# A change to a kernel

A Trainium2 kernel in raw Bass. Each change is traced through the code before it is run; then its result is given, and at the end why.

## The inputs

From the reference program:

~~~python
kernel_name = 'mk_adaln_attn_ffn_d1_seqx_r4_2ea6de'
~~~

The reference program's inputs, by name, type and shape:

~~~text
x: float32 [8, 256, 1024]
itok_B_0_23: int32 [8]
itok_B_3_7: int32 [8]
L0_cond_W: float32 [1024, 1024]
L0_cond_b: float32 [1024]
L0_cond_lora_As: float32 [32, 1024, 16]
L0_cond_lora_Bs: float32 [32, 16, 1024]
L0_attn_w_q: float32 [1024, 1024]
L0_attn_w_k: float32 [1024, 256]
L0_attn_w_v: float32 [1024, 256]
L0_attn_w_o: float32 [1024, 1024]
L0_cond2_weight: float32 [8, 1024, 1024]
L0_ffn_router_w: float32 [4, 1024]
L0_ffn_A: float32 [4, 16, 1024]
L0_ffn_B: float32 [4, 1024, 16]
~~~

## The kernel

This version passes the check below. Parts that the changes do not touch are left out, as marked.

~~~python
from contextlib import ExitStack
import numpy as np
import concourse.bass as bass
from concourse import mybir
P = 128
B, T, D = 8, 256, 1024
KT = D // P
H, G, HD = 32, 8, 32
HG = H // G
NKV = G * HD
NQKV = D + 2 * NKV
R = 16
LORA_SCALE = 2.0
E = 4
ER = E * R
EC = ER + E
FFN_SCALE = 4.0
T2 = 2 * T
PAIRS = B // 2
ATT_SCALE = float(HD) ** -0.5
F32 = mybir.dt.float32
F32R = mybir.dt.float32r
I32 = mybir.dt.int32
ACT = mybir.ActivationFunctionType
ALU = mybir.AluOpType
AX = mybir.AxisListType
BLOCKS = ["k0", "q0", "q1", "q2", "v0", "v1", "q3", "k1", "q4", "q5", "q6", "q7"]
NB = len(BLOCKS)
CHUNKS = 3
CB = NB // CHUNKS
# ... lines 31 to 33 left out
def f(ap):
    return ap.bitcast(F32)
BASE = 16512
WQ = BASE
SMALL = WQ + NB * 2 * D * 4
R0 = SMALL + 1024
R1 = R0 + 32768
R2 = R1 + 22528
class Stage:
    pass
def placer(nc):
    def at(name, shape, dt, offset):
        return nc.alloc_sbuf_tensor_at(name, shape, dt, offset=offset)
    return at
def fold_stage(nc, sem, at, ctx, wq, id_sb, idx_sb, ones, W, Wqkv, bias, lora_BT, ident, idx, idx2_sb, idx2,
# ... lines 49 to 60 left out
    psF = ctx.enter_context(nc.psum_tensor("psF", [P, 8, 512], F32))
# ... lines 62 to 76 left out
    def by_batch(ap):
        return ap.rearrange("p k b r -> p b k r")
    def bank(j, m):
        return (m + 2 * j) % 8
    def sync(sp, ahead):
        def load_q(j, k):
            sp.dma_start(q_raw[:, k], Wqkv[k * P:(k + 1) * P, j * 512:(j + 1) * 512]).then_inc(q_landed[k], 16)
        for k in range(KT):
            load_q(0, k)
            sp.dma_start(w_raw[:, k], W[k * P:(k + 1) * P]).then_inc(w_landed[k], 16)
            if k == 0:
                sp.dma_start(idx_sb[:], idx).then_inc(idx_landed, 16)
                sp.dma_start(idx2_sb[:], idx2).then_inc(idx_landed, 16)
            if k == 1:
                sp.dma_start(id_sb[:], ident).then_inc(id_landed, 16)
                sp.dma_start(bias_sb[:], bias).then_inc(bias_landed, 16)
        for j in range(CHUNKS):
            if j + 1 < CHUNKS:
                sp.wait_ge(acc_done, 2 * KT * (j + 1))
                for k in range(KT):
                    sp.wait_ge(b_used, KT * j + k + 1)
                    load_q(j + 1, k)
            else:
                ahead(sp)
            cols = slice(j * 512, (j + 1) * 512)
            sp.wait_ge(bp_done, j + 1)
            for part in range(2):
                sp.dma_start(b_scratch[part, :, cols], f(bp[:, part])).then_inc(bp_stored, 16)
            sp.wait_ge(brow_done, j + 1)
            sp.dma_start(bb_scratch[:, cols], f(brow[:])).then_inc(brow_stored, 16)
    def gpsimd(pool):
        pool.memset(ones[:], 1.0).then_inc(ones_set, 1)
        pool.wait_ge(idx_landed, 32)
        for b in range(B):
            slot = pool.value_load(idx_sb[0:1, b:b + 1], min_val=0, max_val=31)
            pool.dma_start(bt_raw[:, b], lora_BT[bass.ds(slot, 1)].rearrange("s p k r -> p (s k) r")
                           ).then_inc(bt_landed, 16)
    def scalar(act, ahead):
        def split_q(j, k):
            act.wait_ge(q_landed[k], 16 * (j + 1))
            nc.scalar.activation(q_hi[:, k], q_raw[:, k], ACT.Copy).then_inc(q_hi_done, 1)
        for k in range(KT):
            split_q(0, k)
            act.wait_ge(w_landed[k], 16)
            nc.scalar.activation(w_hi[:, k], w_raw[:, k], ACT.Copy).then_inc(w_hi_done, 1)
        act.wait_ge(bt_landed, 16 * B)
        nc.scalar.activation(by_batch(bt_hi[:]), bt_raw[:], ACT.Copy).then_inc(bt_hi_done, 1)
        for j in range(CHUNKS):
            if j == CHUNKS - 1:
                ahead(act, False)
            for m in range(KT):
                act.wait_ge(tile_done, KT * j + m + 1)
                nc.scalar.activation(wq[:, CB * j:CB * (j + 1), 0, m * P:(m + 1) * P],
                                     psF[:, bank(j, m)].rearrange("p (u c) -> p u c", u=CB),
                                     ACT.Copy).then_inc(tile_hi, 1)
            if j + 1 < CHUNKS:
                for k in range(KT):
                    split_q(j + 1, k)
            else:
                ahead(act, True)
            act.wait_ge(b_used, KT * (j + 1))
            if j:
                act.wait_ge(bp_stored, 32 * j)
            nc.scalar.activation(bp[:, 0], psF[:, bank(j, 0)], ACT.Copy).then_inc(bp_hi_done, 1)
            act.wait_ge(bias_done, j + 1)
            nc.scalar.activation(brow[:], psF[0:2, bank(j, 1)], ACT.Copy).then_inc(brow_hi_done, 1)
    def vector(dve, ahead):
        def split_q(j, k):
            dve.wait_ge(q_hi_done, KT * j + k + 1)
            dve.tensor_tensor(q_lo[:, k], q_raw[:, k], f(q_hi[:, k]), ALU.subtract).then_inc(q_lo_done, 1)
        def accumulate(j):
            if j:
                dve.wait_ge(brow_stored, 16 * j)
            else:
                dve.wait_ge(bias_landed, 16)
            for k in range(KT):
                dve.wait_ge(q_lo_done, KT * j + k + 1)
                for part, q in enumerate((q_hi, q_lo)):
                    n = 2 * (KT * j + k) + part
                    if k == 0 and part == 0:
                        dve.tensor_scalar(acc[:], f(q[:, k]), bias_sb[:, k:k + 1], None, ALU.mult).then_inc(acc_done, 1)
                    else:
                        dve.wait_ge(acc_done, n)
                        dve.scalar_tensor_tensor(acc[:], f(q[:, k]), bias_sb[:, k:k + 1], acc[:],
                                                 ALU.mult, ALU.add).then_inc(acc_done, 1)
        for k in range(KT):
            split_q(0, k)
            dve.wait_ge(w_hi_done, k + 1)
            dve.tensor_tensor(w_lo[:, k], w_raw[:, k], f(w_hi[:, k]), ALU.subtract).then_inc(w_lo_done, 1)
        dve.wait_ge(bt_hi_done, 1)
        dve.tensor_tensor(by_batch(bt_lo[:]), bt_raw[:], by_batch(f(bt_hi[:])), ALU.subtract).then_inc(bt_lo_done, 1)
        dve.wait_ge(id_landed, 16)
        for j in range(CHUNKS):
            accumulate(j)
            if j == CHUNKS - 1:
                ahead(dve, False)
            for m in range(KT):
                dve.wait_ge(tile_hi, KT * j + m + 1)
                units, cols = slice(CB * j, CB * (j + 1)), slice(m * P, (m + 1) * P)
                dve.tensor_tensor(wq[:, units, 1, cols], psF[:, bank(j, m)].rearrange("p (u c) -> p u c", u=CB),
                                  f(wq[:, units, 0, cols]), ALU.subtract).then_inc(tile_lo, 1)
            if j + 1 < CHUNKS:
                for k in range(KT):
                    split_q(j + 1, k)
            else:
                ahead(dve, True)
            dve.wait_ge(bp_hi_done, j + 1)
            dve.tensor_tensor(bp[:, 1], psF[:, bank(j, 0)], f(bp[:, 0]), ALU.subtract).then_inc(bp_done, 1)
            dve.wait_ge(brow_hi_done, j + 1)
            dve.scalar_tensor_tensor(brow[:], f(brow[:]), id_sb[0:2, 1:2], psF[0:2, bank(j, 1)],
                                     ALU.mult, ALU.subtract).then_inc(brow_done, 1)
    def tensor(pe):
        for j in range(CHUNKS):
            for k in range(KT):
                if j == 0:
                    pe.wait_ge(w_lo_done, k + 1)
                pe.wait_ge(q_lo_done, KT * j + k + 1)
                for m in range(KT):
                    if j and k == 0:
                        if m < 6:
                            pe.wait_ge(tile_lo, KT * (j - 1) + m + 3)
                        elif m == 6:
                            pe.wait_ge(bp_done, j)
                        else:
                            pe.wait_ge(brow_done, j)
                    for i, (w, q) in enumerate(((w_hi, q_hi), (w_hi, q_lo), (w_lo, q_hi))):
                        mm = pe.matmul(psF[:, bank(j, m)], w[:, k, m * P:(m + 1) * P], q[:, k],
                                       start=(k == 0 and i == 0), stop=(k == KT - 1 and i == 2))
                    if k == KT - 1:
                        mm.then_inc(tile_done, 1)
                if j == CHUNKS - 1 and k < KT - 1:
                    mm.then_inc(w_used, 1)
            if j == 0:
                pe.wait_ge(bt_lo_done, 1)
            pe.wait_ge(tile_lo, KT * j + 1)
            for k in range(KT):
                for i, (b, q) in enumerate(((bt_hi, q_hi), (bt_hi, q_lo), (bt_lo, q_hi))):
                    mm = pe.matmul(psF[:, bank(j, 0)], b[:, k].rearrange("p b r -> p (b r)"), q[:, k],
                                   start=(k == 0 and i == 0), stop=(k == KT - 1 and i == 2))
                mm.then_inc(b_used, 1)
            if j == 0:
                pe.wait_ge(ones_set, 1)
            pe.wait_ge(tile_lo, KT * j + 2)
            pe.wait_ge(acc_done, 2 * KT * (j + 1))
            pe.matmul(psF[0:2, bank(j, 1)], ones[:, 0:2], acc[:], start=True, stop=True).then_inc(bias_done, 1)
    st.sync, st.gpsimd, st.scalar, st.vector, st.tensor = sync, gpsimd, scalar, vector, tensor
    return st
WORK = [
    (["v0"], ["q1:0-4"]),
    (["q1:4-8"], ["v1"]),
    (["v2"], ["q2:0-4"]),
    (["q2:4-8"], ["v3"]),
    (["q3:0-4"], ["q3:4-6"]),
    (["q3:6-8", "k1:0-2"], ["k1:2-4"]),
    (["k1:4-8"], ["q4:0-2"]),
    (["q4:2-8"], ["q5:0-2"]),
    (["q5:2-5"], ["q5:5-6"]),
    (["q5:6-8", "q6:0-1"], ["q6:1-2"]),
    (["q6:2-5"], ["q6:5-6"]),
    (["q6:6-8", "q7:0-1"], ["q7:1-2"]),
    (["q7:2-5"], ["q7:5-6"]),
    (["q7:6-8"], []),
    (["+u", "+k0:0-5"], ["+k0:5-8", "+q0:0-1"]),
    (["+q0:1-8"], []),
]
SEQ = ["u", "k0", "q0", "v0", "q1", "v1", "v2", "q2", "v3", "q3", "k1", "q4", "q5", "q6", "q7"]
NS = len(SEQ)
SEQ_DVE = [u for u in SEQ if u[0] != "v"]
ND = len(SEQ_DVE)
STEPS = 2 * G
N = PAIRS * STEPS
def work(n, part):
    for w in WORK[n % STEPS][part] if n < N else []:
        p = n // STEPS + (w[0] == "+")
        u, _, ks = w.lstrip("+").partition(":")
        first, end = (int(v) for v in ks.split("-")) if ks else (0, KT)
        if p < PAIRS:
            yield p, u, first, end
def finished(n, part):
    return [(p, u) for p, u, _, end in work(n, part) if end == KT]
def unit(p, u):
    return NS * p + SEQ.index(u)
def dve_unit(p, u):
    return ND * p + SEQ_DVE.index(u)
def attend_stage(nc, sem, at, ctx, wq, id_sb, idx_sb, ones, nmax, nmax_parts, before, ahead, xT, lora_A, b_scratch,
                 bb_scratch, oT):
    KK = 2
    TILES = 4
    st = Stage()
    x = at("x_hl", [P, KT, 2, T2], F32R, R0)
    x_raw = at("x_raw", [P, 4, T2], F32, R1)
    a_stack = at("a_stack", [P, 2, KT, 4 * R], F32R, R1 + 8192)
    u_t = at("u_t", [32, T2], F32, R1 + 12288)
    a_raw = at("a_raw", [P, 2, KT, R], F32, R1 + 12288)
    u_stack = at("u_stack", [98, T2], F32R, R1 + 14336)
    b_stack = at("b_stack", [98, NQKV], F32R, R1 + 16384)
    k_stack = at("k_stack", [98, 2, G, T], F32R, R2)
    q_stack = at("q_stack", [98, 2, 2, HG, T], F32R, R2 + 16384)
    probs = at("probs", [P, 2, KK, HG * T], F32, R2 + 32768)
    v_sb = at("v_sb", [P, 2, KK, G, HD], F32, R2 + 49152)
    nmax_rows = at("nmax_rows", [16, 2, P], F32, R2 + 53248)
    o_sb = at("o_sb", [P, 2, T], F32, R2 + 54272)
    rden = at("rden", [P, T], F32, R2 + 56320)
    psP = ctx.enter_context(nc.psum_tensor("psP", [P, 2, 512], F32))
    psS = ctx.enter_context(nc.psum_tensor("psS", [P, 2, 512], F32))
    psT = ctx.enter_context(nc.psum_tensor("psT", [P, 2, 512], F32))
    psO = ctx.enter_context(nc.psum_tensor("psO", [P, 2, T], F32))
    psM = ctx.enter_context(nc.psum_tensor("psM", [P, 512], F32))
# ... lines 285 to 289 left out
    proj_done, proj_act, proj_dve = sem("proj_done"), sem("proj_act"), sem("proj_dve")
    half_hi = sem("half_hi")
    k_dup = [sem(f"k_dup{j}") for j in range(2)]
    q_dup = [sem(f"q_dup{j}") for j in range(2)]
    s_done, s_max = sem("s_done"), sem("s_max")
    nmax_hi, nmax_lo = sem("nmax_hi"), sem("nmax_lo")
    turned, rows_done, rows_landed = sem("turned"), sem("rows_done"), sem("rows_landed")
    st_done, exp_done = sem("st_done"), sem("exp_done")
    pv_done, rden_done, o_copied = sem("pv_done"), sem("rden_done"), sem("o_copied")
    o_stored = [sem(f"o_stored{i}") for i in range(2)]
    st.proj_done, st.proj_act, st.proj_dve, st.s_max = proj_done, proj_act, proj_dve, s_max
    st.exp_done, st.pv_done, st.o_copied, st.o_stored = exp_done, pv_done, o_copied, o_stored
    def both(ap):
        return ap.rearrange("p (b t) -> p b t", b=2)
    def where(n):
        s = n % STEPS
        return n // STEPS, s // 2, s % 2, (s // 2) % 2
    def bank(p, u):
        return unit(p, u) % 2
    def load_x(sp, p, k):
        sp.dma_start(both(x_raw[:, k % 4]), xT[2 * p:2 * p + 2, :, k].rearrange("b p t -> p b t")
                     ).then_inc(x_landed[k % 4], 16)
    def split_x_hi(act, p, k):
        act.wait_ge(x_landed[k % 4], 16 * (2 * p + k // 4 + 1))
        if p:
            act.wait_ge(x_used, KT * (p - 1) + k + 1)
        elif k < KT - 1:
            act.wait_ge(before.w_used, k + 1)
        else:
            act.wait_ge(before.tile_done, CHUNKS * KT)
        nc.scalar.activation(x[:, k, 0], x_raw[:, k % 4], ACT.Copy).then_inc(x_hi_done, 1)
    def split_x_lo(dve, p, k):
        dve.wait_ge(x_hi_done, KT * p + k + 1)
        dve.tensor_tensor(x[:, k, 1], x_raw[:, k % 4], f(x[:, k, 0]), ALU.subtract).then_inc(x_lo_done, 1)
    def split_a_hi(act, p):
        act.wait_ge(a_landed, 32 * (p + 1))
        if p == 0:
            act.wait_ge(filled, 1)
        for c in range(2):
            ins = nc.scalar.activation(a_stack[:, c, :, c * R:(c + 1) * R], a_raw[:, c], ACT.Copy)
        ins.then_inc(a_hi_done, 1)
    def split_a_lo(dve, p):
        dve.wait_ge(a_hi_done, p + 1)
        for c in range(2):
            ins = dve.tensor_tensor(a_stack[:, c, :, (2 + c) * R:(3 + c) * R], a_raw[:, c],
                                    f(a_stack[:, c, :, c * R:(c + 1) * R]), ALU.subtract)
        ins.then_inc(a_lo_done, 1)
# ... lines 337 to 342 left out
    def ahead_scalar(act, last):
        for k in [KT - 1] if last else range(KT - 1):
            split_x_hi(act, 0, k)
        if not last:
            split_a_hi(act, 0)
    def ahead_vector(dve, last):
        for k in [KT - 1] if last else range(KT - 1):
            split_x_lo(dve, 0, k)
        if not last:
            split_a_lo(dve, 0)
    def sync(sp):
        def load_b(p):
            if p:
                sp.wait_ge(proj_done, unit(p, "u"))
            for part, row in ((0, 0), (1, 32), (0, 64)):
                sp.dma_start(f(b_stack[row:row + 32]), b_scratch[part, 32 * p:32 * p + 32]).then_inc(b_landed, 16)
            sp.dma_start(f(b_stack[96:98]), bb_scratch).then_inc(b_landed, 16)
        def double(p, u):
            j = int(u[1:] or 0)
            if u[0] in "qk":
                sp.wait_ge(proj_act, unit(p, u) + 1)
            if u[0] == "q":
                sp.dma_start(f(q_stack[64:96, j % 2]), f(q_stack[0:32, j % 2])).then_inc(q_dup[j % 2], 16)
            elif u[0] == "k":
                sp.dma_start(f(k_stack[32:64, :, 4 * j:4 * j + 4]),
                             f(k_stack[0:32, :, 4 * j:4 * j + 4])).then_inc(k_dup[j], 16)
        def step(n):
            p, g, c, slot = where(n)
            s = n % STEPS
            for part in range(2):
                for unit_ in finished(n, part):
                    double(*unit_)
            if n < N:
                sp.wait_ge(rows_done, n + 1)
                for part in range(2):
                    sp.dma_start(f(q_stack[96 + part:97 + part, slot, c].rearrange("p h t -> p (h t)")),
                                 nmax_rows[8 * part:8 * part + 8, n % 2]).then_inc(rows_landed, 16)
            if n >= 2:
                po, go, co, _ = where(n - 2)
                sp.wait_ge(o_copied, n - 1)
                sp.dma_start(oT[2 * po + co, :, go], o_sb[:, n % 2]).then_inc(o_stored[n % 2], 16)
            if n < N and p + 1 < PAIRS:
                if s == 2:
                    for k in range(4):
                        sp.wait_ge(x_lo_done, KT * p + k + 5)
                        load_x(sp, p + 1, k)
                if s == 12:
                    for k in range(4, KT):
                        sp.wait_ge(x_lo_done, KT * (p + 1) + k - 3)
                        load_x(sp, p + 1, k)
                if s == 13:
                    load_b(p + 1)
            ahead.sync(sp, n)
        sp.wait_ge(before.bp_stored, 32 * CHUNKS)
        sp.wait_ge(before.brow_stored, 16 * CHUNKS)
        load_b(0)
        for u in ("k0", "q0"):
            double(0, u)
        for n in range(N + 2):
            step(n)
    def gpsimd(pool):
        def load_a(p):
            for c in range(2):
                slot = pool.value_load(idx_sb[0:1, 2 * p + c:2 * p + c + 1], min_val=0, max_val=31)
                pool.dma_start(a_raw[:, c], lora_A[bass.ds(slot, 1)].rearrange("s p k r -> p (s k) r")
                               ).then_inc(a_landed, 16)
        pool.wait_ge(before.w_used, 6)
        load_a(0)
        pool.memset(f(a_stack[:]), 0.0).then_inc(filled, 1)
        pool.wait_ge(filled, 1)
        pool.memset(f(u_stack[96:98]), -1.0).then_inc(filled, 1)
        pool.wait_ge(filled, 2)
        pool.wait_ge(before.bias_done, CHUNKS)
        pool.memset(f(k_stack[96:98]), 1.0).then_inc(filled, 1)
        for p in range(1, PAIRS):
            pool.wait_ge(u_lo_done, p)
            load_a(p)
        ahead.gpsimd(pool)
    def scalar(act):
        def copy_u(p):
            act.wait_ge(proj_done, unit(p, "u") + 1)
            nc.scalar.activation(u_t[:], psP[32:64, bank(p, "u")], ACT.Copy).then_inc(proj_act, 1)
            act.wait_ge(proj_dve, dve_unit(p, "u") + 1)
            nc.scalar.activation(u_stack[0:32], u_t[:], ACT.Copy, scale=LORA_SCALE).then_inc(u_hi_done, 1)
            act.wait_ge(u_hi_done, p + 1)
            nc.scalar.activation(u_stack[32:64], f(u_stack[0:32]), ACT.Copy).then_inc(u_dup_done, 1)
        def copy_heads(p, u, to):
            act.wait_ge(proj_done, unit(p, u) + 1)
            for h in range(HG):
                ins = nc.scalar.activation(to(h), both(psP[32 * h:32 * h + 32, bank(p, u)]), ACT.Copy)
                if h == 1:
                    ins.then_inc(half_hi, 1)
            ins.then_inc(proj_act, 1)
        def copy_k(p, j):
            if p:
                act.wait_ge(st_done, TILES * (STEPS * (p - 1) + 8 * (j + 1)))
            copy_heads(p, f"k{j}", lambda i: k_stack[0:32, :, 4 * j + i])
        def copy_q(p, g):
            read_by = STEPS * p + 2 * g - 3
            if read_by >= 0:
                act.wait_ge(st_done, TILES * (read_by + 1))
            copy_heads(p, f"q{g}", lambda h: q_stack[0:32, g % 2, :, h])
        def copy_v(p, t):
            c = t // 2
            act.wait_ge(proj_done, unit(p, f"v{t}") + 1)
            if p:
                act.wait_ge(pv_done, STEPS * p + c - 1)
            nc.scalar.activation(v_sb[:, c, t % 2], psP[:, bank(p, f"v{t}"), 0:NKV].rearrange("p (g d) -> p g d", g=G),
                                 ACT.Copy).then_inc(proj_act, 1)
        def evacuate(p, u):
            if u == "u":
                copy_u(p)
            else:
                {"k": copy_k, "q": copy_q, "v": copy_v}[u[0]](p, int(u[1]))
        def exp(n, i):
            act.wait_ge(st_done, TILES * n + i + 1)
            if i == 0 and n >= 2:
                act.wait_ge(pv_done, n - 1)
            nc.scalar.activation(probs[:, n % 2, i % 2, (i // 2) * 512:(i // 2 + 1) * 512], psT[:, i % 2],
                                 ACT.Exp, scale=ATT_SCALE).then_inc(exp_done, 1)
        def step(n):
            p, s = n // STEPS, n % STEPS
            for unit_ in finished(n, 0):
                if unit_[1] == "u":
                    evacuate(*unit_)
            if 1 <= n <= N:
                exp(n - 1, 0)
                exp(n - 1, 1)
            if s == 13 and p + 1 < PAIRS:
                for k in range(4, KT):
                    split_x_hi(act, p + 1, k)
            for unit_ in finished(n, 0):
                if unit_[1] != "u":
                    evacuate(*unit_)
            for unit_ in finished(n, 1):
                if unit_[1][0] == "v":
                    evacuate(*unit_)
            if 1 <= n <= N:
                exp(n - 1, 2)
                exp(n - 1, 3)
            if n < N:
                act.wait_ge(turned, n + 1)
                nc.scalar.activation(nmax_rows[:, n % 2], psM[0:16, 0:P], ACT.Copy).then_inc(rows_done, 1)
            for unit_ in finished(n, 1):
                if unit_[1][0] != "v":
                    evacuate(*unit_)
            if n < N and p + 1 < PAIRS:
                if s == 8:
                    split_a_hi(act, p + 1)
                if s == 12:
                    for k in range(4):
                        split_x_hi(act, p + 1, k)
            ahead.scalar(act, n)
        act.wait_ge(filled, 3)
        for u in ("u", "k0", "q0"):
            evacuate(0, u)
        for n in range(N + 2):
            step(n)
    def vector(dve):
        def lows(p, u, to, hi):
            for h in range(HG):
                if h == 0:
                    dve.wait_ge(half_hi, 10 * p + [v for v in SEQ if v[0] in "qk"].index(u) + 1)
                if h == 2:
                    dve.wait_ge(proj_act, unit(p, u) + 1)
                ins = dve.tensor_tensor(to(h), both(psP[32 * h:32 * h + 32, bank(p, u)]), f(hi(h)), ALU.subtract)
            ins.then_inc(proj_dve, 1)
        def evacuate(p, u):
            j = int(u[1:] or 0)
            if u == "u":
                dve.wait_ge(proj_act, unit(p, "u") + 1)
                dve.tensor_tensor(u_t[:], psP[0:32, bank(p, "u")], u_t[:], ALU.add).then_inc(proj_dve, 1)
                dve.wait_ge(u_hi_done, p + 1)
                dve.scalar_tensor_tensor(u_stack[64:96], u_t[:], LORA_SCALE, f(u_stack[0:32]),
                                         ALU.mult, ALU.subtract).then_inc(u_lo_done, 1)
            elif u[0] == "k":
                lows(p, u, lambda i: k_stack[64:96, :, 4 * j + i], lambda i: k_stack[0:32, :, 4 * j + i])
            elif u[0] == "q":
                lows(p, u, lambda h: q_stack[32:64, j % 2, :, h], lambda h: q_stack[0:32, j % 2, :, h])
        def maxima(n, i):
            hp, qt = i // 2, i % 2
            dve.wait_ge(s_done, TILES * n + i + 1)
            dve.tensor_reduce(nmax[:, n % 2, 2 * hp:2 * hp + 2, qt], psS[:, i % 2].rearrange("p (h k) -> p h k", h=2),
                              AX.X, ALU.max, negate=True).then_inc(s_max, 1)
        def split_maxima(n):
            flat = nmax[:, n % 2].rearrange("p h q -> p (h q)")
            dve.wait_ge(s_max, TILES * (n + 1))
            dve.tensor_copy(nmax_parts[:, n % 2, 0:8], flat).then_inc(nmax_hi, 1)
            dve.wait_ge(nmax_hi, n + 1)
            dve.tensor_tensor(nmax_parts[:, n % 2, 8:16], flat, f(nmax_parts[:, n % 2, 0:8]),
                              ALU.subtract).then_inc(nmax_lo, 1)
        def normalise(n):
            dve.wait_ge(pv_done, n + 1)
            dve.reciprocal(rden[:], psO[:, 1]).then_inc(rden_done, 1)
            if n >= 2:
                dve.wait_ge(o_stored[n % 2], 16 * (n // 2))
            dve.wait_ge(rden_done, n + 1)
            dve.tensor_tensor(o_sb[:, n % 2], psO[:, 0], rden[:], ALU.mult).then_inc(o_copied, 1)
        def step(n):
            p, s = n // STEPS, n % STEPS
            if n < N:
                maxima(n, 0)
                maxima(n, 1)
            for unit_ in finished(n, 0):
                if unit_[1] == "u":
                    evacuate(*unit_)
            if n < N:
                maxima(n, 2)
                maxima(n, 3)
                split_maxima(n)
            if s == 13 and p + 1 < PAIRS:
                for k in range(4, KT):
                    split_x_lo(dve, p + 1, k)
            for unit_ in finished(n, 0):
                if unit_[1] != "u":
                    evacuate(*unit_)
            if n >= 2:
                normalise(n - 2)
            for unit_ in finished(n, 1):
                evacuate(*unit_)
            if n < N and p + 1 < PAIRS:
                if s == 8:
                    split_a_lo(dve, p + 1)
                if s == 12:
                    for k in range(4):
                        split_x_lo(dve, p + 1, k)
            ahead.vector(dve, n)
        dve.wait_ge(filled, 3)
        for u in ("u", "k0", "q0"):
            evacuate(0, u)
        for n in range(N + 2):
            step(n)
    def tensor(pe):
        def free(p, u):
            i = unit(p, u) - 2
            if i >= 0:
                pe.wait_ge(proj_act, i + 1)
                q, v = i // NS, SEQ[i % NS]
                if v in SEQ_DVE:
                    pe.wait_ge(proj_dve, dve_unit(q, v) + 1)
            else:
                pe.wait_ge(before.tile_lo, CHUNKS * KT)
        def project_u(p):
            free(p, "u")
            pe.wait_ge(a_lo_done, p + 1)
            out = psP[0:64, bank(p, "u")]
            for c in range(2):
                cols = slice(c * T, (c + 1) * T)
                for k in range(KT):
                    if c == 0:
                        pe.wait_ge(x_lo_done, KT * p + k + 1)
                    if k == 0:
                        pe.matmul(out[:, cols], a_stack[:, c, k], x[:, k, 0, cols], start=True, stop=False)
                    pe.matmul(out[0:32, cols], a_stack[:, c, k, 0:32], x[:, k, 1, cols], start=False, stop=False,
                              skip_group_check=True)
                    if k:
                        mm = pe.matmul(out[:, cols], a_stack[:, c, k], x[:, k, 0, cols], start=False,
                                       stop=(k == KT - 1))
            mm.then_inc(proj_done, 1)
        def low_rank_ready(p):
            pe.wait_ge(b_landed, 64 * (p + 1))
            pe.wait_ge(u_dup_done, p + 1)
            pe.wait_ge(u_lo_done, p + 1)
        def project(p, u, first, end):
            if first == 0:
                free(p, u)
            i = BLOCKS.index(u)
            out = psP[:, bank(p, u)]
            for k in range(first, end):
                for n_, (w, part) in enumerate(((0, 0), (0, 1), (1, 0))):
                    mm = pe.matmul(out, wq[:, i, w, k * P:(k + 1) * P], x[:, k, part],
                                   start=(k == 0 and n_ == 0), stop=False)
                if u == "q7":
                    mm.then_inc(x_used, 1)
            if end == KT:
                if u == "k0":
                    low_rank_ready(p)
                pe.matmul(out, b_stack[:, i * P:(i + 1) * P], u_stack[:], start=False, stop=True).then_inc(proj_done, 1)
        def project_v(p, t):
# ... lines 622 to 628 left out
            pe.matmul(out, u_stack[:, toks], b_stack[:, i * P:(i + 2) * P], start=False, stop=True).then_inc(proj_done, 1)
        def run_work(n, part):
            for p, u, first, end in work(n, part):
                if u == "u":
                    project_u(p)
                elif u[0] == "v":
                    project_v(p, int(u[1]))
                else:
                    project(p, u, first, end)
        def scores(n, i):
            p, g, c, slot = where(n)
            hp, qt = i // 2, i % 2
            if i == 0:
                if n == 0:
                    pe.wait_ge(filled, 3)
                pe.wait_ge(proj_dve, dve_unit(p, f"q{g}") + 1)
                pe.wait_ge(q_dup[slot], 16 * (4 * p + g // 2 + 1))
                if g % 4 == 0:
                    pe.wait_ge(k_dup[g // 4], 16 * (p + 1))
            if n or i >= 2:
                pe.wait_ge(s_max, TILES * n + i - 1)
            for j in range(2):
                mm = pe.matmul(psS[:, i % 2, j * T:(j + 1) * T], q_stack[0:96, slot, c, 2 * hp + j, qt * P:(qt + 1) * P],
                               k_stack[0:96, c, g], start=True, stop=True)
            mm.then_inc(s_done, 1)
        def scores_t(n, i):
            p, g, c, slot = where(n)
            hp, kt = i // 2, i % 2
            if i == 0:
                pe.wait_ge(rows_landed, 32 * (n + 1))
            if n or i >= 2:
                pe.wait_ge(exp_done, TILES * n + i - 1)
            pe.matmul(psT[:, kt], k_stack[0:98, c, g, kt * P:(kt + 1) * P],
                      q_stack[0:98, slot, c, 2 * hp:2 * hp + 2].rearrange("p h t -> p (h t)"),
                      start=True, stop=True).then_inc(st_done, 1)
        def outputs(n):
            p, g, c, _ = where(n)
            pe.wait_ge(exp_done, TILES * (n + 1))
            if n:
                pe.wait_ge(o_copied, n)
            if g == 0:
                pe.wait_ge(proj_act, unit(p, f"v{2 * c + 1}") + 1)
            for half in range(2):
                for kt in range(KK):
                    for h in range(HG):
                        mm = pe.matmul(psO[HD * h:HD * h + HD, half], ones[:] if half else v_sb[:, c, kt, g],
                                       probs[:, n % 2, kt, h * T:(h + 1) * T], start=(kt == 0), stop=(kt == KK - 1))
            mm.then_inc(pv_done, 1)
        def turn(n):
            pe.wait_ge(nmax_lo, n + 1)
            pe.transpose(psM[0:16, 0:P], f(nmax_parts[:, n % 2]), id_sb[:]).then_inc(turned, 1)
        def step(n):
            for part in range(2):
                if n < N:
                    scores(n, 2 * part)
                    scores(n, 2 * part + 1)
                run_work(n, part)
                if 1 <= n <= N:
                    scores_t(n - 1, 2 * part)
                    scores_t(n - 1, 2 * part + 1)
            if n >= 2:
                outputs(n - 2)
            if n < N:
                turn(n)
        project_u(0)
        project(0, "k0", 0, KT)
        project(0, "q0", 0, KT)
        for n in range(N + 2):
            step(n)
    st.ahead_sync, st.ahead_scalar, st.ahead_vector = ahead_sync, ahead_scalar, ahead_vector
    st.sync, st.gpsimd, st.scalar, st.vector, st.tensor = sync, gpsimd, scalar, vector, tensor
    return st
def finish_stage(nc, sem, at, ctx, wq, id_sb, idx_sb, before, ahead, xT, oT, Wo, cond2, RA, ffn_B, outT):
    RAW, SPLIT = 4, 2
    ROWS_AT = [[0], [1], [2], [3], [4], [5], [6, 7], []]
    YT = KT // 2
    CH = 16
# ... lines 706 to 723 left out
    psW = ctx.enter_context(nc.psum_tensor("psW", [P, 2, 512], F32))
    psG = ctx.enter_context(nc.psum_tensor("psG", [P, 2, 512], F32))
    psY = ctx.enter_context(nc.psum_tensor("psY", [P, 2, 512], F32))
    psX = ctx.enter_context(nc.psum_tensor("psX", [P, 2, 512], F32))
# ... lines 728 to 745 left out
    stored = sem("stored")
    def o_part(c, part):
        return wq[:, 8 + 2 * c + part].rearrange("p w (k t) -> p (w k) t", t=T)
    def o_land(c):
        return o_raw[:, c, 1]
    def load_o(sp, n):
        if n >= 2:
            sp.wait_ge(wo_done, KT * (n - 1))
        sp.dma_start(o_land(n % 2), oT[n]).then_inc(o_landed, 16)
    def ahead_sync(sp, n):
        if n == N - 3:
            sp.wait_ge(before.proj_done, PAIRS * NS)
            for k in range(KT):
                sp.dma_start(wo_raw[:, k, 1], Wo[k * P:(k + 1) * P]).then_inc(wo_landed[k], 16)
            sp.dma_start(ra_raw[:], RA).then_inc(const_landed, 16)
            for i in range(2):
                sp.wait_ge(before.o_stored[i], 16 * G)
            load_o(sp, 0)
    def load_x(sp, n):
        sp.dma_start(x_sb[:, n % 2], xT[n]).then_inc(x_landed[n % 2], 16)
    def sync(sp):
        def store(n):
            sp.wait_ge(y_added, YT * (n + 1))
            sp.dma_start(outT[n], x_sb[:, n % 2]).then_inc(stored, 16)
        sp.wait_ge(before.pv_done, N)
        sp.wait_ge(before.o_copied, N)
        load_x(sp, 0)
        load_x(sp, 1)
        for half in range(2):
            sp.dma_start(fb_raw[ER * half:ER * (half + 1)], ffn_B).then_inc(fb_landed, 16)
        for s in before.o_stored:
            sp.wait_ge(s, 16 * N // 2)
        for n in range(B):
            if n + 1 < B:
                load_o(sp, n + 1)
            if n:
                store(n - 1)
                if n + 1 < B:
                    sp.wait_ge(stored, 16 * n)
                    load_x(sp, n + 1)
        store(B - 1)
        sp.wait_ge(stored, 16 * B)
    def gpsimd(pool):
        for n in range(B):
            slot = pool.value_load(idx_sb[0:1, n:n + 1], min_val=0, max_val=7)
            for k in range(KT):
                if n == 0 and k == 0:
                    pool.wait_ge(before.proj_done, PAIRS * NS)
                if KT * n + k >= RAW:
                    pool.wait_ge(cond_lo_done, KT * n + k - RAW + 1)
                pool.dma_start(cond_raw[:, k % RAW], cond2[bass.ds(slot, 1), k].rearrange("s p d -> (s p) d")
                               ).then_inc(cond_landed[k % RAW], 16)
    def scale_hi(act, n):
        act.wait_ge(o_landed, 16 * (n + 1))
        nc.scalar.activation(o_part(n % 2, 0), o_land(n % 2), ACT.Copy).then_inc(o_hi_done, 1)
    def scale_lo(dve, n):
        dve.wait_ge(o_hi_done, n + 1)
        dve.tensor_tensor(o_part(n % 2, 1), o_land(n % 2), f(o_part(n % 2, 0)), ALU.subtract).then_inc(o_lo_done, 1)
    def ahead_scalar(act, n):
        if n >= N - 2:
            for k in (2 * (n - N + 2), 2 * (n - N + 2) + 1):
                act.wait_ge(wo_landed[k], 16)
                nc.scalar.activation(wq[:, k, 0], wo_raw[:, k, 1], ACT.Copy).then_inc(wo_hi_done, 1)
        if n == N + 1:
            scale_hi(act, 0)
    def ahead_vector(dve, n):
        if n >= N - 2:
            for k in (2 * (n - N + 2), 2 * (n - N + 2) + 1):
                dve.wait_ge(wo_hi_done, k + 1)
                dve.tensor_tensor(wq[:, k, 1], wo_raw[:, k, 1], f(wq[:, k, 0]), ALU.subtract).then_inc(wo_lo_done, 1)
        if n == N + 1:
            scale_lo(dve, 0)
    def ahead_gpsimd(pool):
        pass
    def scalar(act):
        def cond_row(r):
            act.wait_ge(cond_landed[r % RAW], 16 * (r // RAW + 1))
            if r >= SPLIT:
                act.wait_ge(cond_used, r - SPLIT + 1)
            nc.scalar.activation(cond_hi[:, r % SPLIT], cond_raw[:, r % RAW], ACT.Copy).then_inc(cond_hi_done, 1)
        def gates(n):
            act.wait_ge(shifted, n)
            nc.scalar.activation(gate[:], beats[:], ACT.Exp).then_inc(gate_exp, 1)
        def gated_part(n):
            act.wait_ge(gated_turned, n)
            nc.scalar.activation(gated_hi[:], psX[:, 1, 0:T], ACT.Copy, scale=FFN_SCALE).then_inc(gated_hi_done, 1)
        def batch(n):
            if n == 0:
                nc.scalar.activation(ra_hi[:], ra_raw[:], ACT.Copy).then_inc(ra_hi_done, 1)
                cond_row(0)
                cond_row(1)
            else:
                gates(n)
            cond_row(KT * n + 2)
            cond_row(KT * n + 3)
            if n:
                gated_part(n)
            for k in (4, 5, 6, 7):
                cond_row(KT * n + k)
            if n + 1 < B:
                scale_hi(act, n + 1)
            if n == 0:
                act.wait_ge(fb_landed, 32)
                nc.scalar.activation(fb_stack[:], fb_raw[:], ACT.Copy).then_inc(fb_hi_done, 1)
            act.wait_ge(cond_used, KT * (n + 1))
            nc.scalar.activation(g_sb[:], psG[0:EC].rearrange("p a b -> p (a b)"), ACT.Copy).then_inc(g_copied, 1)
            if n + 1 < B:
                cond_row(KT * (n + 1))
                cond_row(KT * (n + 1) + 1)
        act.wait_ge(const_landed, 16)
        act.wait_ge(before.pv_done, N)
        act.wait_ge(before.o_copied, N)
        for n in range(B):
            batch(n)
        gates(B)
        gated_part(B)
# ... lines 862 to 874 left out
            def step(ins):
                done[0] += 1
                ins.then_inc(chain, 1)
                dve.wait_ge(chain, CH * (n - 1) + done[0] + 1)
# ... lines 879 to 1046 left out
_INS = ["xT", "itok_A", "itok_C", "W", "bias", "lora_A", "lora_BT", "Wqkv", "Wo", "cond2", "RA", "ffn_B", "ident"]
def build(nc, a, outT):
    oT = nc.dram_tensor("o_scratch", (B, P, G, T), F32).ap()
    b_scratch = nc.dram_tensor("b_scratch", (2, P, NQKV), F32).ap()
    bb_scratch = nc.dram_tensor("bb_scratch", (2, NQKV), F32).ap()
    with ExitStack() as outer:
        def sem(name):
            return outer.enter_context(nc.semaphore(name))
        at = placer(nc)
# ... lines 1056 to 1097 left out
def kernel(x, itok_B_0_23, itok_B_3_7, L0_cond_W, L0_cond_b, L0_cond_lora_As, L0_cond_lora_Bs, L0_attn_w_q,
# ... lines 1099 to 1123 left out
    for name in _INS:
        v = np.ascontiguousarray(arrays[name])
        sent[f"in_{name}"] = v
        aps[name] = nc.dram_tensor(f"in_{name}", v.shape, mybir.dt.from_np(v.dtype), kind="ExternalInput").ap()
    outT = nc.dram_tensor("outT", (B, P, KT, T), F32, kind="ExternalOutput").ap()
# ... lines 1129 to 1133 left out
~~~

## The check

Each version is built for the chip and then run in the instruction-level simulator with its race detector on. The run must end, and the outputs must be finite and agree with the reference within bounds. A version can fail by a data race, a semaphore race, a deadlock, NaN or inf, wrong values, a read of memory that it has not written, or a refusal by the build. The simulator fills memory that was never written with NaN and refuses most reads of bytes that still belong to an earlier tile. The race detector takes semaphore waits and drains, with what follows from them, as order. Queue order serves between TensorE's matmuls and transposes, except in the row-tile case below; on another engine it does not order a compute instruction's write after an earlier compute instruction's read, whatever the distance. It also counts as data races, when nothing orders them, two engines on one PSUM bank and 32-partition quadrant, reads included; two matmuls from different row tiles of one tiling mode into one bank and quadrant; and two Pool instructions in which different Q7 cores both read or both write the same 16 partitions, the cores being counted from each operand's start partition. A wait on an engine's compute instruction covers its earlier compute instructions. Most reads of SBUF or PSUM bytes last written under another tensor's name are refused, padding included.

## Change 1, to the kernel above

~~~diff
--- before.py
+++ after.py
@@ -222,24 +222,24 @@
     st.sync, st.gpsimd, st.scalar, st.vector, st.tensor = sync, gpsimd, scalar, vector, tensor
     return st
 WORK = [
-    (["v0"], ["q1:0-4"]),
-    (["q1:4-8"], ["v1"]),
-    (["v2"], ["q2:0-4"]),
-    (["q2:4-8"], ["v3"]),
-    (["q3:0-4"], ["q3:4-6"]),
-    (["q3:6-8", "k1:0-2"], ["k1:2-4"]),
-    (["k1:4-8"], ["q4:0-2"]),
-    (["q4:2-8"], ["q5:0-2"]),
-    (["q5:2-5"], ["q5:5-6"]),
-    (["q5:6-8", "q6:0-1"], ["q6:1-2"]),
-    (["q6:2-5"], ["q6:5-6"]),
-    (["q6:6-8", "q7:0-1"], ["q7:1-2"]),
-    (["q7:2-5"], ["q7:5-6"]),
+    (["q2:0-3"], ["q2:3-6"]),
+    (["v0"], ["q2:6-8"]),
+    (["v1"], ["v2"]),
+    (["v3"], ["q3:0-3"]),
+    (["q3:3-6"], ["q3:6-8", "k1:0-2"]),
+    (["k1:2-5"], ["k1:5-8"]),
+    (["q4:0-4"], ["q4:4-8"]),
+    (["q5:0-3"], ["q5:3-5"]),
+    (["q5:5-8"], ["q6:0-2"]),
+    (["q6:2-4"], ["q6:4-6"]),
+    (["q6:6-8", "q7:0-1"], ["q7:1-3"]),
+    (["q7:3-5"], ["q7:5-6"]),
     (["q7:6-8"], []),
-    (["+u", "+k0:0-5"], ["+k0:5-8", "+q0:0-1"]),
-    (["+q0:1-8"], []),
+    (["+u", "+k0:0-3"], ["+k0:3-7"]),
+    (["+k0:7-8", "+q0:0-3"], ["+q0:3-8"]),
+    (["+q1:0-4"], ["+q1:4-8"]),
 ]
-SEQ = ["u", "k0", "q0", "v0", "q1", "v1", "v2", "q2", "v3", "q3", "k1", "q4", "q5", "q6", "q7"]
+SEQ = ["u", "k0", "q0", "q1", "v0", "q2", "v1", "v2", "v3", "q3", "k1", "q4", "q5", "q6", "q7"]
 NS = len(SEQ)
 SEQ_DVE = [u for u in SEQ if u[0] != "v"]
 ND = len(SEQ_DVE)
@@ -262,6 +262,7 @@
                  bb_scratch, oT):
     KK = 2
     TILES = 4
+    QS = 3
     st = Stage()
     x = at("x_hl", [P, KT, 2, T2], F32R, R0)
     x_raw = at("x_raw", [P, 4, T2], F32, R1)
@@ -271,8 +272,8 @@
     u_stack = at("u_stack", [98, T2], F32R, R1 + 14336)
     b_stack = at("b_stack", [98, NQKV], F32R, R1 + 16384)
     k_stack = at("k_stack", [98, 2, G, T], F32R, R2)
-    q_stack = at("q_stack", [98, 2, 2, HG, T], F32R, R2 + 16384)
-    probs = at("probs", [P, 2, KK, HG * T], F32, R2 + 32768)
+    q_stack = at("q_stack", [98, QS, 2, HG, T], F32R, R2 + 16384)
+    probs = at("probs", [P, KK, HG * T], F32, R2 + 40960)
     v_sb = at("v_sb", [P, 2, KK, G, HD], F32, R2 + 49152)
     nmax_rows = at("nmax_rows", [16, 2, P], F32, R2 + 53248)
     o_sb = at("o_sb", [P, 2, T], F32, R2 + 54272)
@@ -290,10 +291,11 @@
     proj_done, proj_act, proj_dve = sem("proj_done"), sem("proj_act"), sem("proj_dve")
     half_hi = sem("half_hi")
     k_dup = [sem(f"k_dup{j}") for j in range(2)]
-    q_dup = [sem(f"q_dup{j}") for j in range(2)]
+    q_dup = [sem(f"q_dup{j}") for j in range(QS)]
     s_done, s_max = sem("s_done"), sem("s_max")
     nmax_hi, nmax_lo = sem("nmax_hi"), sem("nmax_lo")
-    turned, rows_done, rows_landed = sem("turned"), sem("rows_done"), sem("rows_landed")
+    turned, rows_done = sem("turned"), sem("rows_done")
+    rows_landed = [sem(f"rows_landed{i}") for i in range(2)]
     st_done, exp_done = sem("st_done"), sem("exp_done")
     pv_done, rden_done, o_copied = sem("pv_done"), sem("rden_done"), sem("o_copied")
     o_stored = [sem(f"o_stored{i}") for i in range(2)]
@@ -303,7 +305,7 @@
         return ap.rearrange("p (b t) -> p b t", b=2)
     def where(n):
         s = n % STEPS
-        return n // STEPS, s // 2, s % 2, (s // 2) % 2
+        return n // STEPS, s // 2, s % 2, (n // 2) % QS
     def bank(p, u):
         return unit(p, u) % 2
     def load_x(sp, p, k):
@@ -362,43 +364,45 @@
             if u[0] in "qk":
                 sp.wait_ge(proj_act, unit(p, u) + 1)
             if u[0] == "q":
-                sp.dma_start(f(q_stack[64:96, j % 2]), f(q_stack[0:32, j % 2])).then_inc(q_dup[j % 2], 16)
+                slot = (G * p + j) % QS
+                sp.dma_start(f(q_stack[64:96, slot]), f(q_stack[0:32, slot])).then_inc(q_dup[slot], 16)
             elif u[0] == "k":
                 sp.dma_start(f(k_stack[32:64, :, 4 * j:4 * j + 4]),
                              f(k_stack[0:32, :, 4 * j:4 * j + 4])).then_inc(k_dup[j], 16)
         def step(n):
-            p, g, c, slot = where(n)
-            s = n % STEPS
-            for part in range(2):
-                for unit_ in finished(n, part):
-                    double(*unit_)
-            if n < N:
-                sp.wait_ge(rows_done, n + 1)
+            p, s = n // STEPS, n % STEPS
+            for unit_ in finished(n, 0):
+                double(*unit_)
+            if 1 <= n <= N:
+                _, _, c, slot = where(n - 1)
+                sp.wait_ge(rows_done, n)
                 for part in range(2):
                     sp.dma_start(f(q_stack[96 + part:97 + part, slot, c].rearrange("p h t -> p (h t)")),
-                                 nmax_rows[8 * part:8 * part + 8, n % 2]).then_inc(rows_landed, 16)
-            if n >= 2:
-                po, go, co, _ = where(n - 2)
-                sp.wait_ge(o_copied, n - 1)
-                sp.dma_start(oT[2 * po + co, :, go], o_sb[:, n % 2]).then_inc(o_stored[n % 2], 16)
+                                 nmax_rows[8 * part:8 * part + 8, (n - 1) % 2]).then_inc(rows_landed[(n - 1) % 2], 16)
+            if n >= 3:
+                po, go, co, _ = where(n - 3)
+                sp.wait_ge(o_copied, n - 2)
+                sp.dma_start(oT[2 * po + co, :, go], o_sb[:, (n - 3) % 2]).then_inc(o_stored[(n - 3) % 2], 16)
+            for unit_ in finished(n, 1):
+                double(*unit_)
             if n < N and p + 1 < PAIRS:
                 if s == 2:
                     for k in range(4):
                         sp.wait_ge(x_lo_done, KT * p + k + 5)
                         load_x(sp, p + 1, k)
-                if s == 12:
+                if s == 11:
                     for k in range(4, KT):
                         sp.wait_ge(x_lo_done, KT * (p + 1) + k - 3)
                         load_x(sp, p + 1, k)
-                if s == 13:
+                if s == 12:
                     load_b(p + 1)
             ahead.sync(sp, n)
         sp.wait_ge(before.bp_stored, 32 * CHUNKS)
         sp.wait_ge(before.brow_stored, 16 * CHUNKS)
         load_b(0)
-        for u in ("k0", "q0"):
+        for u in ("k0", "q0", "q1"):
             double(0, u)
-        for n in range(N + 2):
+        for n in range(N + 3):
             step(n)
     def gpsimd(pool):
         def load_a(p):
@@ -438,10 +442,10 @@
                 act.wait_ge(st_done, TILES * (STEPS * (p - 1) + 8 * (j + 1)))
             copy_heads(p, f"k{j}", lambda i: k_stack[0:32, :, 4 * j + i])
         def copy_q(p, g):
-            read_by = STEPS * p + 2 * g - 3
+            slot, read_by = (G * p + g) % QS, 2 * (G * p + g - QS) + 1
             if read_by >= 0:
                 act.wait_ge(st_done, TILES * (read_by + 1))
-            copy_heads(p, f"q{g}", lambda h: q_stack[0:32, g % 2, :, h])
+            copy_heads(p, f"q{g}", lambda h: q_stack[0:32, slot, :, h])
         def copy_v(p, t):
             c = t // 2
             act.wait_ge(proj_done, unit(p, f"v{t}") + 1)
@@ -456,9 +460,9 @@
                 {"k": copy_k, "q": copy_q, "v": copy_v}[u[0]](p, int(u[1]))
         def exp(n, i):
             act.wait_ge(st_done, TILES * n + i + 1)
-            if i == 0 and n >= 2:
-                act.wait_ge(pv_done, n - 1)
-            nc.scalar.activation(probs[:, n % 2, i % 2, (i // 2) * 512:(i // 2 + 1) * 512], psT[:, i % 2],
+            if i == 0 and n:
+                act.wait_ge(pv_done, n)
+            nc.scalar.activation(probs[:, i % 2, (i // 2) * 512:(i // 2 + 1) * 512], psT[:, i % 2],
                                  ACT.Exp, scale=ATT_SCALE).then_inc(exp_done, 1)
         def step(n):
             p, s = n // STEPS, n % STEPS
@@ -466,9 +470,12 @@
                 if unit_[1] == "u":
                     evacuate(*unit_)
             if 1 <= n <= N:
-                exp(n - 1, 0)
-                exp(n - 1, 1)
-            if s == 13 and p + 1 < PAIRS:
+                act.wait_ge(turned, n)
+                nc.scalar.activation(nmax_rows[:, (n - 1) % 2], psM[0:16, 0:P], ACT.Copy).then_inc(rows_done, 1)
+            if 2 <= n <= N + 1:
+                exp(n - 2, 0)
+                exp(n - 2, 1)
+            if n < N and s == 12 and p + 1 < PAIRS:
                 for k in range(4, KT):
                     split_x_hi(act, p + 1, k)
             for unit_ in finished(n, 0):
@@ -477,26 +484,23 @@
             for unit_ in finished(n, 1):
                 if unit_[1][0] == "v":
                     evacuate(*unit_)
-            if 1 <= n <= N:
-                exp(n - 1, 2)
-                exp(n - 1, 3)
-            if n < N:
-                act.wait_ge(turned, n + 1)
-                nc.scalar.activation(nmax_rows[:, n % 2], psM[0:16, 0:P], ACT.Copy).then_inc(rows_done, 1)
+            if 2 <= n <= N + 1:
+                exp(n - 2, 2)
+                exp(n - 2, 3)
             for unit_ in finished(n, 1):
                 if unit_[1][0] != "v":
                     evacuate(*unit_)
             if n < N and p + 1 < PAIRS:
                 if s == 8:
                     split_a_hi(act, p + 1)
-                if s == 12:
+                if s == 11:
                     for k in range(4):
                         split_x_hi(act, p + 1, k)
             ahead.scalar(act, n)
         act.wait_ge(filled, 3)
-        for u in ("u", "k0", "q0"):
+        for u in ("u", "k0", "q0", "q1"):
             evacuate(0, u)
-        for n in range(N + 2):
+        for n in range(N + 3):
             step(n)
     def vector(dve):
         def lows(p, u, to, hi):
@@ -518,7 +522,8 @@
             elif u[0] == "k":
                 lows(p, u, lambda i: k_stack[64:96, :, 4 * j + i], lambda i: k_stack[0:32, :, 4 * j + i])
             elif u[0] == "q":
-                lows(p, u, lambda h: q_stack[32:64, j % 2, :, h], lambda h: q_stack[0:32, j % 2, :, h])
+                slot = (G * p + j) % QS
+                lows(p, u, lambda h: q_stack[32:64, slot, :, h], lambda h: q_stack[0:32, slot, :, h])
         def maxima(n, i):
             hp, qt = i // 2, i % 2
             dve.wait_ge(s_done, TILES * n + i + 1)
@@ -550,27 +555,27 @@
                 maxima(n, 2)
                 maxima(n, 3)
                 split_maxima(n)
-            if s == 13 and p + 1 < PAIRS:
+            if n < N and s == 12 and p + 1 < PAIRS:
                 for k in range(4, KT):
                     split_x_lo(dve, p + 1, k)
             for unit_ in finished(n, 0):
                 if unit_[1] != "u":
                     evacuate(*unit_)
-            if n >= 2:
-                normalise(n - 2)
+            if n >= 3:
+                normalise(n - 3)
             for unit_ in finished(n, 1):
                 evacuate(*unit_)
             if n < N and p + 1 < PAIRS:
                 if s == 8:
                     split_a_lo(dve, p + 1)
-                if s == 12:
+                if s == 11:
                     for k in range(4):
                         split_x_lo(dve, p + 1, k)
             ahead.vector(dve, n)
         dve.wait_ge(filled, 3)
-        for u in ("u", "k0", "q0"):
+        for u in ("u", "k0", "q0", "q1"):
             evacuate(0, u)
-        for n in range(N + 2):
+        for n in range(N + 3):
             step(n)
     def tensor(pe):
         def free(p, u):
@@ -642,7 +647,7 @@
                 if n == 0:
                     pe.wait_ge(filled, 3)
                 pe.wait_ge(proj_dve, dve_unit(p, f"q{g}") + 1)
-                pe.wait_ge(q_dup[slot], 16 * (4 * p + g // 2 + 1))
+                pe.wait_ge(q_dup[slot], 16 * ((G * p + g) // QS + 1))
                 if g % 4 == 0:
                     pe.wait_ge(k_dup[g // 4], 16 * (p + 1))
             if n or i >= 2:
@@ -655,7 +660,7 @@
             p, g, c, slot = where(n)
             hp, kt = i // 2, i % 2
             if i == 0:
-                pe.wait_ge(rows_landed, 32 * (n + 1))
+                pe.wait_ge(rows_landed[n % 2], 32 * (n // 2 + 1))
             if n or i >= 2:
                 pe.wait_ge(exp_done, TILES * n + i - 1)
             pe.matmul(psT[:, kt], k_stack[0:98, c, g, kt * P:(kt + 1) * P],
@@ -672,28 +677,35 @@
                 for kt in range(KK):
                     for h in range(HG):
                         mm = pe.matmul(psO[HD * h:HD * h + HD, half], ones[:] if half else v_sb[:, c, kt, g],
-                                       probs[:, n % 2, kt, h * T:(h + 1) * T], start=(kt == 0), stop=(kt == KK - 1))
+                                       probs[:, kt, h * T:(h + 1) * T], start=(kt == 0), stop=(kt == KK - 1))
             mm.then_inc(pv_done, 1)
         def turn(n):
             pe.wait_ge(nmax_lo, n + 1)
             pe.transpose(psM[0:16, 0:P], f(nmax_parts[:, n % 2]), id_sb[:]).then_inc(turned, 1)
         def step(n):
-            for part in range(2):
-                if n < N:
-                    scores(n, 2 * part)
-                    scores(n, 2 * part + 1)
-                run_work(n, part)
-                if 1 <= n <= N:
-                    scores_t(n - 1, 2 * part)
-                    scores_t(n - 1, 2 * part + 1)
-            if n >= 2:
-                outputs(n - 2)
             if n < N:
-                turn(n)
+                scores(n, 0)
+                scores(n, 1)
+            run_work(n, 0)
+            if n >= 3:
+                outputs(n - 3)
+            if 1 <= n <= N:
+                turn(n - 1)
+            if 2 <= n <= N + 1:
+                scores_t(n - 2, 0)
+                scores_t(n - 2, 1)
+            if n < N:
+                scores(n, 2)
+                scores(n, 3)
+            run_work(n, 1)
+            if 2 <= n <= N + 1:
+                scores_t(n - 2, 2)
+                scores_t(n - 2, 3)
         project_u(0)
         project(0, "k0", 0, KT)
         project(0, "q0", 0, KT)
-        for n in range(N + 2):
+        project(0, "q1", 0, KT)
+        for n in range(N + 3):
             step(n)
     st.ahead_sync, st.ahead_scalar, st.ahead_vector = ahead_sync, ahead_scalar, ahead_vector
     st.sync, st.gpsimd, st.scalar, st.vector, st.tensor = sync, gpsimd, scalar, vector, tensor
@@ -802,14 +814,14 @@
         dve.wait_ge(o_hi_done, n + 1)
         dve.tensor_tensor(o_part(n % 2, 1), o_land(n % 2), f(o_part(n % 2, 0)), ALU.subtract).then_inc(o_lo_done, 1)
     def ahead_scalar(act, n):
-        if n >= N - 2:
+        if N - 2 <= n < N + 2:
             for k in (2 * (n - N + 2), 2 * (n - N + 2) + 1):
                 act.wait_ge(wo_landed[k], 16)
                 nc.scalar.activation(wq[:, k, 0], wo_raw[:, k, 1], ACT.Copy).then_inc(wo_hi_done, 1)
         if n == N + 1:
             scale_hi(act, 0)
     def ahead_vector(dve, n):
-        if n >= N - 2:
+        if N - 2 <= n < N + 2:
             for k in (2 * (n - N + 2), 2 * (n - N + 2) + 1):
                 dve.wait_ge(wo_hi_done, k + 1)
                 dve.tensor_tensor(wq[:, k, 1], wo_raw[:, k, 1], f(wq[:, k, 0]), ALU.subtract).then_inc(wo_lo_done, 1)
~~~

### Trace

1. The hunks, in order.
- `WORK`, `SEQ`: new schedule and unit numbers: `proj_*`, `half_hi`, `psP` banks.
- `QS = 3`; `q_stack` has three slots, `probs` one, at `R2 + 40960`.
- Three `q_dup`, two `rows_landed`; `where` gives `(n // 2) % QS`.
- SP: rows for n−1, store for n−3, `load_x` at s=11, `load_b` at s=12, q1 in the prologue, N+3 steps.
- `copy_q`: new slot and `read_by`. `exp` waits `pv_done >= n`.
- ACT step: `psM` copy first, `exp(n - 2)`, x splits at s=11 and 12.
- DVE: slot, `normalise(n - 3)`, x splits.
- PE: `q_dup` and `rows_landed` counts; order `outputs(n - 3)`, `turn(n - 1)`, `scores_t(n - 2)`.
- `ahead_scalar`, `ahead_vector`: bounded to N−2..N+1.

2. Space. `q_stack`: 3·2·4·256·4 = 24576 bytes, ending at R2+40960. `probs`: 2·1024·4 = 8192, ending at R2+49152, the start of `v_sb`. No overlap, no growth. The placements of the fold and finish stages are left out. Operands keep their engines and memories.

3. Do units finish in `SEQ` order, although q2 starts before v0? Finishes: u, k0, q0, q1, v0 (step 1, part 0), q2 (1,1), v1 (2,0), v2 (2,1), v3 (3,0), q3 (4,1), k1 (5,1), q4 (6,1), q5 (8,0), q6 (10,0), q7 (12,0), +u (13,0), +k0 (14,0), +q0 (14,1), +q1 (15,1). That is `SEQ`, and ACT and DVE evacuate in the same order, ten q/k units a pair for `half_hi`. Every unit's k ranges cover 0–8.

4. Banks. q2 is unit 5, bank 1; `free` waits for unit 3 (q1, bank 1). v0 is unit 4, bank 0, so q2's open accumulation is untouched. In pair 1, q2 (unit 20) starts in step 16 and waits for unit 18, evacuated at the end of step 15. +k0 (16) waits for q7 (step 12), +q0 (17) for u (step 13), +q1 (18) for k0 (step 14). Each target is evacuated in an earlier step.

5. `q_stack` slots. Group 8p+g uses slot (8p+g)%3, equal to `(n // 2) % QS` for n = 16p+2g+c. `read_by` is the last step of the group three back, and `scores_t(read_by)` runs in PE step read_by+2.
- q3: read_by 1, done in step 3, copied in step 4.
- q7: read_by 9, step 11, copied in 12.
- +q1 (group 9): read_by 13, end of PE step 15; the copy follows `exp(13, 3)` in ACT step 15, which already needs `st_done >= 56`.
- Group 10: read_by 15, step 17, again after the exps.
The DVE lows follow through `half_hi`, the dup DMA through `proj_act`. Group 3 waits `q_dup[0] >= 32`, group 31 `q_dup[1] >= 176` (groups 1, 4, …, 31: eleven DMAs). The next increment on a slot follows `st_done`, hence both waits.

6. `rows_landed`. Rows n add 32 to `rows_landed[n % 2]`: n=0 waits 32, n=2 waits 64, n=63 waits 1024. Can rows n+2 help meet the wait for rows n? They are issued after `rows_done >= n + 3`, which follows `turn(n + 2)` in PE step n+3, later than the wait in step n+2. The Trainium skill, "DMA: Bandwidth & Descriptors", asks for one semaphore per in-flight slot, and this split gives that.

7. `nmax_rows[:, (n - 1) % 2]`, written in ACT step n, was read by the DMA of rows n−3. `act.wait_ge(turned, n)` follows `scores_t(n - 3, 0)` in PE step n−1, which waited for that DMA. `nmax_parts` slot n%2 was read by `turn(n - 2)` in PE step n−1; DVE first waits `s_done` from step n. The same chain, through `nmax_lo >= n - 1`, orders the rewrite of `nmax`.

8. `psM`. `turn` used to follow `scores_t(n - 1)` and its rows wait; that order is gone. `turn(n - 1)` needs the copy of ACT step n−1 finished. For n ≥ 3, `outputs(n - 3)` precedes it and waits `exp_done >= 4(n - 2)`, raised by `exp(n - 3, 3)` later in ACT step n−1; that wait covers the copy. For n=1 no earlier copy exists. For n=2 no `outputs` runs: `scores(2, 0..1)` and `nmax_lo >= 2` reach nothing of ACT's step 1. Only v1 stands between. The head of `project_v` is left out. What the printed lines show: v1 (unit 6) writes bank 0, which `copy_v` reads for v0 in ACT step 1 after the `psM` copy, and `free(0, "v1")` evaluates to `proj_act >= 5`, that very instruction. No printed line shows a race here; the order is not provable either.

9. Single `probs`. `exp(n, 0)` waits `pv_done >= n`, so `outputs(n - 1)` has finished; exps 1–3 sit behind that wait. `outputs(n - 1)` runs in PE step n+2 and needs exps of ACT step n+1 and `o_copied >= n - 1` from DVE step n+1. No cycle. `outputs(n)` reads after `exp_done >= 4(n + 1)`.

10. `v_sb`, `k_stack`. `copy_v` for v0 of pair 1 waits `pv_done >= 15`: `outputs(14)`, the last c=0 reader, runs in PE step 17 right after v0. v2 waits 16: `outputs(15)` in step 18, before v2's projection. `outputs(16)` (step 19) needs v1 (step 18); `outputs(17)` (step 20) needs v3 (step 19). k1 of pair 1 waits `st_done >= 64`, reached in step 17, copied in step 21.

11. x and b. At s=11 splits k=0..3 wait `x_used` up to 4; q7's k=3 runs in step 11, part 0. SP then loads k=4..7 at the end of its step 11, after `x_lo_done` 9..12. ACT step 12 needs `x_used` 8, given by `q7:6-8`; its earlier exps need rows 10, issued before those loads. `project_u` in step 13 gets `x_lo_done` 16 from DVE step 12. `load_b(1)` waits `proj_done >= 15`, the end of q7, the last reader of `b_stack`.

12. SP order. `double` for part 0 of step n waits on ACT behind `exp(n - 2, 1)`, whose rows went out in SP step n−1. `normalise(n)` (DVE step n+3) waits for store n−2 (SP step n+1). All dependencies point backwards.

13. Ends. The prologue's q copies follow `low_rank_ready(0)`, so `b_landed`, `bp_stored` and `brow_stored`. Step 66 runs `outputs(63)`, `normalise(63)` and store 63; each `o_stored` reaches 512 = `16 * N // 2`. The new bound keeps k in 0..7 where n=66 would give 8. Rows 96–97 of each slot are written under `q_stack` before `scores_t` reads them.

14. Weighing. Counts, slots and banks agree, and no cycle or unwritten read appears. The one possible fault is `turn(1)` against the first `psM` copy, which rests on the left-out bank wait of v1. The riskiest recurring access is `turn(n - 1)` overwriting `psM`, closed by `pe.wait_ge(exp_done, TILES * (n + 1))` in `outputs`. The version is expected to pass.

Verdict before the run: it passes the check (chance of passing: 85 in 100).

### Result

The version passed the check. It also gave the right result on a Trainium2 chip.

## Why change 1 passed

A near version failed with a semaphore race:

~~~text
SemaphoreRace: SP (I-209) increments semaphore 170:rows_landed from 32 to 48 and is not ordered after PE (I-6331)'s wait for it >= 32, which can be met by SP (I-204) (incremented it to 16), SP (I-205) (incremented it to 32) and also by SP (I-205) (incremented it to 32) and this update: on hardware the wait may pass after either.
~~~

From that version to this one:

~~~diff
--- before.py
+++ after.py
@@ -295,5 +295,6 @@
     s_done, s_max = sem("s_done"), sem("s_max")
     nmax_hi, nmax_lo = sem("nmax_hi"), sem("nmax_lo")
-    turned, rows_done, rows_landed = sem("turned"), sem("rows_done"), sem("rows_landed")
+    turned, rows_done = sem("turned"), sem("rows_done")
+    rows_landed = [sem(f"rows_landed{i}") for i in range(2)]
     st_done, exp_done = sem("st_done"), sem("exp_done")
     pv_done, rden_done, o_copied = sem("pv_done"), sem("rden_done"), sem("o_copied")
@@ -378,5 +379,5 @@
                 for part in range(2):
                     sp.dma_start(f(q_stack[96 + part:97 + part, slot, c].rearrange("p h t -> p (h t)")),
-                                 nmax_rows[8 * part:8 * part + 8, (n - 1) % 2]).then_inc(rows_landed, 16)
+                                 nmax_rows[8 * part:8 * part + 8, (n - 1) % 2]).then_inc(rows_landed[(n - 1) % 2], 16)
             if n >= 3:
                 po, go, co, _ = where(n - 3)
@@ -660,5 +661,5 @@
             hp, kt = i // 2, i % 2
             if i == 0:
-                pe.wait_ge(rows_landed, 32 * (n + 1))
+                pe.wait_ge(rows_landed[n % 2], 32 * (n // 2 + 1))
             if n or i >= 2:
                 pe.wait_ge(exp_done, TILES * n + i - 1)
~~~

The weak place is `rows_landed`. The new PE step puts `turn(n - 1)` before `scores_t(n - 2, 0)`. In step 2, `turn(1)` raises `turned` to 2, ACT copies `psM`, and SP passes `rows_done >= 2` and issues the DMAs of rows 1. PE has not yet waited for rows 0.

On one semaphore those DMAs feed the count awaited for rows 0. The message shows this: I-204 and I-205, likely the two DMAs of rows 0, reach 32. I-209, likely the first DMA of rows 1, goes from 32 to 48, unordered with the wait `>= 32` (I-6331, likely `scores_t(0, 0)`). The message's rule is that a wait must not be meetable by different increments. The Trainium skill, "DMA: Bandwidth & Descriptors", agrees: a later DMA's early completions fill the count, so each in-flight slot needs its own semaphore. Stale rows 96–97 on a chip: not run.

`then_inc(rows_landed[(n - 1) % 2], 16)` and `pe.wait_ge(rows_landed[n % 2], 32 * (n // 2 + 1))` close it. The next increment of `rows_landed[0]` belongs to rows 2, which follow `turn(2)` in PE step 3, after the wait in step 2.

The original kernel shared one semaphore safely because `turn(n)` came after `scores_t(n - 1, 0)` and its wait.

The trace in hindsight. Step 6 decided it: rows n+2 follow `turn(n + 2)`, later than the wait in PE step n+2. Step 6 did not show that rows n+1 go out before that wait, which is what makes the split necessary. Step 14 ranked the `psM` overwrite as riskiest, while the near run failed on `rows_landed`.

Step 8 rested on the left-out head of `project_v` for `turn(1)` against the first `psM` copy. The pass shows the race detector found the two ordered, likely through `free(0, "v1")`, that is `proj_act >= 5`. Step 2 left the fold and finish placements unchecked; no overlap was reported.

To carry over. When a pipeline is deepened so that a consumer waits a step later for its DMA, check whether the next step's DMAs on the same semaphore can be issued before that wait. If they can, and are not ordered after the increments that the wait counts, check that the semaphores are split per in-flight slot and that the next increment on each one follows its wait or the increments that the wait counts.
